# A change to a kernel

A Trainium2 kernel in raw Bass. Each change is traced through the code before it is run; then its result is given, and at the end why.

## The inputs

From the reference program:

~~~python
kernel_name = 'mk_conv_seq_d1_conv_nhwc64_566d78'
_drawn_inputs = setup_inputs
def setup_inputs(seed: int = 0):
    np.random.seed(seed)
    _w = jnp.asarray
    def _rec_inputs():
        import jax
        import jax.numpy as jnp
        _gk = jax.random.key(seed)
        x = 7.22e-05 + 1 * jax.random.normal(jax.random.fold_in(_gk, 1), (8, 128, 128, 64), jnp.float32)
        return x
    x = _rec_inputs()
    def _L0_conv_setup():
        import jax, jax.numpy as jnp
        import numpy as np
        KR = 3
        def _neighborhood(x):
            B, H, W, C = x.shape
            xp = jnp.pad(x, ((0, 0), (1, 1), (1, 1), (0, 0)))
            views = [xp[:, 1 + i:1 + i + H, 1 + j:1 + j + W, :] for i in (-1, 0, 1) for j in (-1, 0, 1)]
            return jnp.stack(views, axis=3)
        def _conv(x, w, b):
            return jax.lax.conv_general_dilated(x, w, window_strides=(1, 1), padding='SAME', dimension_numbers=('NHWC', 'HWIO', 'NHWC')) + b
        key = jax.random.key(seed)
        ks = jax.random.split(key, 10)
        B, H, W, D = (8, 128, 128, 64)
        g = lambda k, shape, fan: jax.random.normal(k, shape, jnp.float32) * np.float32(1.0 / np.sqrt(fan))
        return {'x': jax.random.normal(ks[0], (B, H, W, D), jnp.float32), 'Q_P': g(ks[1], (D, D), D), 'K_P': g(ks[2], (D, D), D), 'V_P': g(ks[3], (D, D), D), 'ff1_kernel': g(ks[4], (3, 3, D, D), 9 * D), 'ff1_bias': jax.random.normal(ks[5], (D,), jnp.float32) * 0.01, 'ff2_kernel': g(ks[6], (3, 3, D, 2 * D), 9 * D), 'ff2_bias': jax.random.normal(ks[7], (2 * D,), jnp.float32) * 0.01, 'ff3_kernel': g(ks[8], (3, 3, 2 * D, D), 9 * 2 * D), 'ff3_bias': jax.random.normal(ks[9], (D,), jnp.float32) * 0.01}
    _L0_conv_all = _L0_conv_setup()
    _L0_conv_in = {k: v for k, v in _L0_conv_all.items() if k in ('Q_P', 'K_P', 'V_P', 'ff1_kernel', 'ff1_bias', 'ff2_kernel', 'ff2_bias', 'ff3_kernel', 'ff3_bias', )}
    del _L0_conv_all
    return {
        "x": x,
        "L0_conv_Q_P": _L0_conv_in["Q_P"],
        "L0_conv_K_P": _L0_conv_in["K_P"],
        "L0_conv_V_P": _L0_conv_in["V_P"],
        "L0_conv_ff1_kernel": _L0_conv_in["ff1_kernel"],
        "L0_conv_ff1_bias": _L0_conv_in["ff1_bias"],
        "L0_conv_ff2_kernel": _L0_conv_in["ff2_kernel"],
        "L0_conv_ff2_bias": _L0_conv_in["ff2_bias"],
        "L0_conv_ff3_kernel": _L0_conv_in["ff3_kernel"],
        "L0_conv_ff3_bias": _L0_conv_in["ff3_bias"],
    }
def setup_inputs(seed=0):
    import zlib
    import numpy as np
    out = dict(_drawn_inputs(seed))
    spreads = {}
    factors = {'L0_conv_ff1_bias': 21.716, 'L0_conv_ff2_bias': 8.0, 'L0_conv_ff3_bias': 8.0}
    for name, (base, spread) in spreads.items():
        noise = np.random.default_rng([zlib.crc32(name.encode()), seed]).standard_normal(out[name].shape)
        drawn = base * np.exp(spread * noise) if base else spread * noise
        out[name] = jnp.asarray(drawn.astype(out[name].dtype))
    for name, factor in factors.items():
        out[name] = (out[name] * factor).astype(out[name].dtype)
    return out
~~~

## The kernel

This version passes the check below. Parts that the changes do not touch are left out, as marked.

~~~python
from contextlib import ExitStack
import concourse.bass as bass
from concourse import mybir
import numpy as np
F32 = mybir.dt.float32
F32R = mybir.dt.float32r
BF16 = mybir.dt.bfloat16
ALU = mybir.AluOpType
ACT = mybir.ActivationFunctionType
AX_X = mybir.AxisListType.X
IMAGES, H, W, C = 8, 128, 128, 64
PAIRS = IMAGES // 2
BAND = 8
# ... lines 14 to 16 left out
PATCH = 8
HALO = PATCH + 2
KEYS = HALO * HALO
PATCHES = W // PATCH
GROUP = 4
GROUPS = PATCHES // GROUP
HALF = PATCHES // 2
WP = W + 2
WT = W // 2
RP = BAND // 2
# ... lines 27 to 32 stand in the diff
LOWER, UPPER = slice(0, C), slice(C, 128)
STREAMS = (2, 1, 0, 3)
PARTS = (slice(1, 3), slice(0, 4, 3))
# ... lines 36 to 42 left out
V, MIX, ASK = 1, 2, 3
# ... lines 44 to 53 left out
def build(nc, x_bands, x_keys, qt2, kt, vbd, w1, w2, w3, b1, b2, b3, window, eye, eye16, out):
    with ExitStack() as ctx:
# ... lines 56 to 59 left out
        def sem(name):
            return ctx.enter_context(nc.semaphore(name))
# ... lines 62 to 65 left out
        w1f = [sb(f"w1f{i}", [128, 4, 2, 128], F32) for i in range(2)]
        w2h = sb("w2h", [128, 4, 4, 128], F32R)
        w2l = sb("w2l", [128, 4, 4, 128], F32R)
        w3f = sb("w3f", [128, 4, 4, 128], F32)
# ... lines 70 to 76 left out
        xc = sb("xc", [128, HALO, WP], F32)
        xs = sb("xs", [128, BAND, W // 2], F32)
        xk = sb("xk", [KEYS, PATCHES, 128], F32)
# ... lines 80 to 82 left out
        expsum = sb("expsum", [128, GROUPS, GROUP], F32)
        expinv = sb("expinv", [128, GROUPS, GROUP], F32)
# ... lines 85 to 90 left out
        m2_sb = sb("m2_sb", [128, 2, RP, 2, WT], F32)
        size = RP * 2 * W
        work = sb("work", [128, 6 * size], F32)
        sums = [work[:, n * size:(n + 1) * size].rearrange("c (s i w) -> c s i w", s=RP, i=2) for n in range(4)]
        sums1 = work[:, 0:size].rearrange("c (n s i w) -> c n s i w", n=2, s=RP, i=2)
        du = work[:, 4 * size:6 * size].rearrange("c (s m i w) -> c s m i w", s=RP, m=4, i=2)
        dt = sb("dt", [128, RP + 1, 4, 2, WT], F32)
        duh = sb("duh", [128, RP + 1, 4, 2, WT], F32R)
# ... lines 99 to 104 stand in the diff
        for slots in (2, 2, 4, 4):
            n = slots * 3 * 128
            raws.append(work[:, at:at + n].rearrange("c (s t n) -> c s t n", s=slots, t=3))
            at += n
        half1 = work[:, at:at + 512].rearrange("c (i s n) -> c i s n", i=2, s=2)
        half2, half3 = (work[:, at + n:at + n + 512].rearrange("c (s n) -> c s n", s=4) for n in (512, 1024))
        w2_mid = dodd[:].rearrange("c s m i w -> c (s m i w)")[:, 0:1024].rearrange("c (m s n) -> c m s n", m=2, s=4)
# ... lines 112 to 118 stand in the diff
        const_in = sem("const_in")
        w1_in = sem("w1_in")
        w2_in = sem("w2_in")
        w3_in = sem("w3_in")
# ... lines 123 to 129 stand in the diff
        qk_ready = sem("qk_ready")
# ... lines 131 to 136 stand in the diff
        r_ready = sem("r_ready")
        scores_done = sem("scores_done")
        max_done = sem("max_done")
# ... lines 140 to 143 left out
        probt_ready = sem("probt_ready")
        mixed = sem("mixed")
        y_ready = sem("y_ready")
        t_ready = sem("t_ready")
        tile_done = sem("tile_done")
        half_done = sem("half_done")
        conv1_done = sem("conv1_done")
        phase_begun = sem("phase_begun")
# ... lines 152 to 154 left out
        relu_done = sem("relu_done")
# ... lines 156 to 184 left out
        def act_reads(G, which, behind=0):
            return G * ACT_READS + (which + 1 + ACT_READS - ACT_READS * behind - (1 if G is FINAL else 0))
        def middle_read(G, which, behind=0):
            n = {CONV1: 1, CONV3: 3, ODD: 5, EVEN: 6}[which]
            return G * DVE_READS + (n + DVE_READS - DVE_READS * behind - (2 if G is FINAL else 0))
        def outer_read(G, which, behind=0):
            n = {CONV1: 2, CONV3: 4, ODD: 7, EVEN: 8}[which]
            return G * DVE_READS + (n + DVE_READS - DVE_READS * behind - (2 if G is FINAL else 0))
        def relus(G, which, behind=0):
            return G * RELUS + ({CONV1: 1, ODD: 2, EVEN: 3}[which] - RELUS * behind)
        def parts(G, part, behind=0):
# ... lines 196 to 198 left out
        def split_weights(engine, wait, raw, wh, wl, mid, half, stage):
            g0, g1, g2 = (raw[:, :, t] for t in range(3))
            engine.tensor_tensor(half, g0, g2, ALU.add).then_inc(stage, 1)
            wait(stage, 1)
            engine.tensor_tensor(mid[:, 0], half, g1, ALU.add)
            engine.tensor_tensor(mid[:, 1], half, g1, ALU.subtract).then_inc(stage, 1)
            wait(stage, 2)
            engine.tensor_scalar(mid, mid, 0.5, None, ALU.mult)
            engine.tensor_scalar(g2, g2, -1.0, None, ALU.mult).then_inc(stage, 1)
            wait(stage, 3)
            streams = ((0, g0), (1, mid[:, 0]), (2, mid[:, 1]), (3, g2))
            for m, g in streams:
                last = engine.tensor_copy(wh[:, m], g)
            last.then_inc(stage, 1)
            wait(stage, 4)
            for m, g in streams:
                last = engine.tensor_tensor(wl[:, m], g, wh[:, m].bitcast(F32), ALU.subtract)
            return last
        def whole_weights(engine, wait, raw, wf, half, stage):
            g0, g1, g2 = (raw[:, :, t] for t in range(3))
            engine.tensor_tensor(half, g0, g2, ALU.add).then_inc(stage, 1)
            wait(stage, 1)
            engine.tensor_tensor(wf[:, 1], half, g1, ALU.add)
            engine.tensor_tensor(wf[:, 2], half, g1, ALU.subtract).then_inc(stage, 1)
            wait(stage, 2)
            engine.tensor_copy(wf[:, 0], g0)
            engine.tensor_scalar(wf[:, 3], g2, -1.0, None, ALU.mult)
            return engine.tensor_scalar(wf[:, 1:3], wf[:, 1:3], 0.5, None, ALU.mult)
        @block.sync
        def _(sp):
            for dst, src in ((qt_sb, qt2), (kt_sb, kt), (v_sb, vbd), (window_sb, window), (eye_sb, eye),
                             (eye16_sb, eye16)):
# ... lines 231 to 239 stand in the diff
                sp.dma_start(xk[:], x_keys[b]).then_inc(xk_in, 16)
            def load_xr(b):
                for i in range(2):
                    for odd, rows in ((i, LOWER), (1 - i, UPPER)):
                        sp.dma_start(xr[rows, :, i],
                                     x_bands[b][i * C:i * C + C, 1 + odd:1 + BAND:2, 1:1 + W]).then_inc(xr_in, 16)
            def keep(to, at, par, lo):
                for i, rows, image in ((0, FULL, FULL), (1, LOWER, UPPER), (1, UPPER, LOWER)):
                    sp.dma_start(kept[rows, to, at:at + 2, i],
                                 tf[image, par, lo:lo + 2, i, 1:1 + W]).then_inc(carried, 16)
            def keep_first(to, par):
                keep(to, 2, par, 0)
            def keep_last(to, par):
                keep(to, 0, par, 2)
            load_xc(0)
            load_xs(0)
# ... lines 256 to 277 stand in the diff
                sp.wait_ge(out_ready, G + 1)
                first = (G + p) * RP
                if k == 1:
                    to = slots[:, bass.ds(first - RP, 12)].rearrange("c (n s) i w -> c n s i w", s=6)[:, :, 0:2]
                    sp.dma_start(to, sums[CONV3].rearrange("c (n s) i w -> c n s i w", n=2)).then_inc(sent, 16)
                else:
                    sp.dma_start(slots[:, bass.ds(first, hi - lo)], sums[CONV3][:, lo:hi]).then_inc(sent, 16)
            def step(G, p, k, b, par, att):
                if att >= V:
                    sp.wait_ge(t_ready, b * 2 + 2)
                    load_xr(b + 1)
                if att >= ASK:
                    sp.wait_ge(scores_done, b * 8 + 24)
                    load_xs(b + 3)
                    load_xc(b + 3)
                sp.wait_ge(conv1_done, G * 8 + 8)
                sp.dma_start(dt[:, 0:1], dt[:, RP:RP + 1]).then_inc(t_kept, 16)
                if att >= MIX:
                    sp.wait_ge(mixed, b * 2 + 4)
                    load_xk(b + 2)
                sp.wait_ge(tile_done, filled(G, CONV3, 3))
                sp.dma_start(dodd[:, 0:2], dodd[:, RP:RP + 2]).then_inc(v_kept, 16)
                sp.dma_start(deven[:, 0:1], deven[:, RP:RP + 1]).then_inc(v_kept, 16)
                if p is not None:
                    store(G, p, k)
                else:
                    sp.wait_ge(out_ready, G + 1)
                if k != DRAIN:
                    keep_last(k % 2, k % 2)
                if att >= V:
                    keep_first(k % 2, par)
                sp.wait_ge(tile_done, filled(G, EVEN, 3))
                for t in (duh, dul):
                    sp.dma_start(t[:, 0:1].bitcast(F32), t[:, RP:RP + 1].bitcast(F32)).then_inc(u_kept, 16)
            schedule(sp, step)
            store(FINAL, PAIRS - 1, LAST)
            sp.wait_ge(sent, 16 * (FINAL + 2))
            sp.wait_ge(t_kept, 16 * (FINAL + 1))
            sp.wait_ge(u_kept, 32 * (FINAL + 1))
# ... lines 317 to 331 stand in the diff
                        to = (UPPER if rows is LOWER else LOWER) if swap else rows
                        bank = r_banks[to, n].rearrange("c (a r s) -> c a r s", r=PATCH, s=PATCH)
                        nc.tensor.matmul(bank, qk[rows],
                                         band[rows].rearrange("c r (a s) -> c a r s", s=PATCH),
                                         start=True, stop=True).then_inc(done, 1)
            banks = [[both[:, n, 0:GROUP * KEYS].rearrange("q (a n) -> q a n", n=KEYS) for n in range(2)]
                     for both in score_banks]
            def masks(half):
                mask = window_sb[:].rearrange("q (o n) -> q o n", o=1).broadcast_to([128, GROUP, KEYS])
                for n, swap in ((0, False), (1, True)):
# ... lines 342 to 348 stand in the diff
                        for rows in (LOWER, UPPER):
                            to = (UPPER if rows is LOWER else LOWER) if swap else rows
                            mm = nc.tensor.matmul(banks[half][n][to, a], rq[rows, patch],
                                                  xc[rows, :, patch * PATCH:patch * PATCH + HALO],
                                                  start=False, stop=a == GROUP - 1)
                            if a == GROUP - 1:
                                mm.then_inc(scores_done, 1)
            def turn(b, half):
                for a in range(HALF):
                    for n, rows in enumerate((LOWER, UPPER)):
                        last = nc.tensor.transpose(score_banks[half][0:KEYS, n, a * C:(a + 1) * C],
# ... lines 360 to 381 stand in the diff
                lo, hi = pairs1(k)
                if k == 0 and rows is not FULL:
                    lo = 1
                bank = conv_banks[:, i if m in (1, 2) else 2 + i]
                mm = nc.tensor.matmul(bank[(LOWER, UPPER)[o], n * 256 + lo * 64:n * 256 + hi * 64],
                                      w1f[i][rows, m, s, o * C:o * C + C], dt[rows, lo + s:hi + s, m, i],
# ... lines 388 to 390 left out
            def wholes(k, outer, first, ahead=None):
                for n, m in enumerate((0, 3) if outer else (2, 1)):
                    for i in range(2):
                        if ahead and n == i == 1:
                            ahead()
                        for o in ((0,) if k == DRAIN else (0, 1)):
                            tap1(k, i, m, n, FULL, o, o, first and n == 0, n == 1 and (k == DRAIN or not first))
            def quarters(k, outer, first):
                for n, m in enumerate((0, 3) if outer else (2, 1)):
                    for i, rows, o in ((0, LOWER, 0), (0, UPPER, 1), (1, UPPER, 0), (1, LOWER, 1)):
                        if o == 1 or k != DRAIN:
                            tap1(k, i, m, n, rows, o, 1 - o, n == 0 and (first or k == DRAIN), n == 1 and not first)
            def conv3_tile(G, k, j, ahead=None):
                if j == 0:
                    pe.wait_ge(dve_read, middle_read(RUN, EVEN) if G is FINAL else middle_read(G, CONV1))
# ... lines 406 to 409 left out
                bank = conv_banks[:, bank_of(CONV3, j)]
# ... lines 411 to 429 left out
                tap(1, 3, False, True).then_inc(tile_done, 1)
# ... lines 431 to 442 left out
            def begin2(G, k, j, b, att):
# ... lines 444 to 449 left out
                elif j == 2:
                    if att == ASK:
                        pe.wait_ge(probt_ready, b * 2 + 5)
                    elif att == MIX:
                        pe.wait_ge(y_ready, b * 2 + 4)
                    pe.wait_ge(du_high, G * 2 + 2)
                elif j == 3:
                    if att == ASK:
                        pe.wait_ge(probt_ready, b * 2 + 6)
                    elif att:
                        pe.wait_ge(t_ready, b * 2 + 2)
# ... lines 461 to 471 left out
            def end2(G, k, j, ahead=None):
# ... lines 473 to 478 left out
                odd.then_inc(tile_done, 1)
                even.then_inc(tile_done, 1)
            pe.wait_ge(const_in, 16 * 9)
            nc.tensor.matmul(near_banks[:, 0, 0:C], qt_sb[:], kt_sb[:], start=True, stop=True).then_inc(qk_done, 1)
# ... lines 483 to 518 stand in the diff
                    pe.wait_ge(dve_read, middle_read(G, EVEN))
                    if att:
                        pe.wait_ge(dt_done, b * 2 + 2)
                    else:
                        pe.wait_ge(t_kept, G * 16 + 32)
                    if att == ASK:
                        await_r(b + 3)
            def await_v(G, b, att):
                if att:
                    pe.wait_ge(dve_read, outer_read(G, EVEN, 1))
                    pe.wait_ge(y_ready, b * 2 + 2)
                if att == ASK:
                    pe.wait_ge(r_ready, b * 2 + 6)
            def await_turn(b):
                pe.wait_ge(y_ready, b * 2 + 4)
                pe.wait_ge(prob_ready, b * GROUPS + 3 * GROUPS)
            def values_and_scores(b, att):
                if att:
                    v_product(b)
                if att == ASK:
                    masks(0)
                    scores(b + 2, 0)
                    pe.wait_ge(t_ready, b * 2 + 2)
                    pe.sem_inc(phase_begun)
                    masks(1)
                    scores(b + 2, 1)
# ... lines 545 to 551 stand in the diff
                    wholes(k, True, True)
                    quarters(k, True, False)
                else:
                    quarters(k, False, True)
                    wholes(k, False, False, lambda: await_v(G, b, att))
                    if att:
                        v_product(b)
                    quarters(k, True, True)
                    if att == ASK:
                        masks(0)
                        scores(b + 2, 0)
                        pe.wait_ge(t_ready, b * 2 + 2)
                        pe.sem_inc(phase_begun)
# ... lines 565 to 579 stand in the diff
                begin2(G, k, 0, b, att)
                go_on2(G, k, 0)
                begin2(G, k, 1, b, att)
# ... lines 583 to 589 left out
                end2(G, k, 2)
                end2(G, k, 3, lambda: await_next(G, b, att))
            def pair(g0, last=False):
# ... lines 593 to 599 stand in the diff
            pair(RUN - BANDS, True)
            for n, att in enumerate((MIX, V, 0)):
                step(RUN - 3 + n, 2, RUN - 2 + n, att)
            step(RUN, DRAIN, RUN, 0)
            for j in range(4):
                conv3_tile(FINAL, LAST, j)
        @block.scalar
        def _(act):
            def exps(b, g):
                act.wait_ge(max_done, b * GROUPS + (g + 1))
                for a in range(GROUP):
                    last = nc.scalar.activation(prob[:, g, a], score_banks[g // 2][:, g % 2, a * KEYS:(a + 1) * KEYS],
# ... lines 612 to 621 stand in the diff
                               r_banks[:, half].rearrange("c (a n) -> c a n", n=C)).then_inc(r_ready, 1)
            def keep_turned(b, half):
                act.wait_ge(turned, b * 4 + (2 * half + 2))
                nc.scalar.copy(probt[:, half],
                               score_banks[half][0:KEYS].rearrange("n i (a q) -> n i a q", q=C)).then_inc(probt_ready, 1)
# ... lines 627 to 633 left out
            def keep_m2(G, k, which):
                lo, hi = pairs(which, k)
                act.wait_ge(tile_done, filled(G, which, 0))
                if which == CONV3:
                    act.wait_ge(dve_read, middle_read(RUN, EVEN) if G is FINAL else middle_read(G, EVEN, 1))
                else:
                    act.wait_ge(dve_read, middle_read(G, CONV1 if which == ODD else CONV3))
                bank = (conv_banks[:, 0] if which == CONV3 else conv2_bank(which, 0)).rearrange("c (s i w) -> c s i w",
                                                                                                i=2, w=WT)
                nc.scalar.copy(m2_sb[:, which % 2, lo:hi], bank[:, lo:hi]).then_inc(act_read, 1)
            def relu_conv1(G, k):
# ... lines 645 to 647 left out
                to = relued[CONV1]
# ... lines 649 to 654 left out
            def relu_conv2(G, k, which, behind=0):
# ... lines 656 to 658 left out
                to = relued[which]
                if k == DRAIN and which == EVEN:
                    nc.scalar.copy(to[:, 1, :, 1:1 + W], zeros[:, 0])
                nc.scalar.activation(to[:, lo:hi, :, 1:1 + W], sums[which][:, lo:hi], ACT.Relu,
                                     bias=bias[:, 1:2]).then_inc(relu_done, 1)
            def u_high(G, k, part):
                act.wait_ge(d_done[CONV1], parts(G, part))
                if part == 0:
                    act.wait_ge(u_kept, G * 32 + 32)
                streams, n = PARTS[part], new_slots(CONV1, k)
# ... lines 669 to 684 stand in the diff
                    keep_r(b + 2, 0)
                if p is not None:
                    relu_conv2(G, None, ODD, 1)
                if att == ASK:
                    keep_r(b + 2, 1)
# ... lines 690 to 695 stand in the diff
                if att == ASK:
                    exps(b + 2, 1)
                keep_m2(G, k, CONV3)
                if att == ASK:
                    exps(b + 2, 2)
                u_high(G, k, 0)
                if att == ASK:
# ... lines 703 to 718 left out
        def _(dve):
            def max_scores(b, g):
                dve.wait_ge(scores_done, b * 8 + (4 * (g // 2) + 4))
                nc.vector.tensor_reduce(negmax[:, g],
                                        score_banks[g // 2][:, g % 2, 0:GROUP * KEYS].rearrange("q (a n) -> q a n",
                                                                                                n=KEYS),
                                        AX_X, ALU.max, negate=True).then_inc(max_done, 1)
            def scale(b, g):
                dve.wait_ge(exp_done, b * GROUPS + (g + 1))
                nc.vector.reciprocal(expinv[:, g], expsum[:, g]).then_inc(inv_done, 1)
# ... lines 729 to 742 stand in the diff
                lo, hi = pairs3(k)
                dve.wait_ge(dve_read, outer_read(G, CONV3))
                dve.wait_ge(carried, carries(k, b))
# ... lines 746 to 748 left out
            def transform(to, src, slots, part, done):
                if part == 0:
                    x1, x2 = (src[:, 0:slots, :, c:c + W - 1:2] for c in (1, 2))
                    nc.vector.tensor_tensor(to[:, 0:slots, 2], x2, x1, ALU.subtract)
                    nc.vector.tensor_tensor(to[:, 0:slots, 1], x1, x2, ALU.add).then_inc(done, 1)
# ... lines 754 to 757 left out
            def t_inputs(G, b, par, part):
                if part == 0:
                    dve.wait_ge(t_ready, b * 2 + 2)
                    if G is not None:
                        dve.wait_ge(t_kept, G * 16 + 32)
                    else:
                        dve.wait_ge(pool_zeroed, 1)
# ... lines 765 to 770 left out
            def middle(G, k, which):
                lo, hi = pairs(which, k)
                bank = (conv_banks[:, 1] if which == CONV3 else conv2_bank(which, 1)).rearrange("c (s i w) -> c s i w",
# ... lines 774 to 777 left out
                dve.wait_ge(tile_done, filled(G, which, 1))
# ... lines 779 to 787 left out
            def middle1(G, k):
                lo, hi = pairs1(k)
                m1 = conv_banks[:, 0:2, 256 + lo * 64:256 + hi * 64].rearrange("c i (s w) -> c s i w", w=WT)
                m2 = m2_sb[:, 0, lo:hi]
                dve.wait_ge(act_read, act_reads(G, CONV1))
                dve.wait_ge(conv1_done, G * 8 + 4)
                nc.vector.tensor_tensor(sums1[:, 0, lo:hi], m1, m2, ALU.add)
                nc.vector.tensor_tensor(sums1[:, 1, lo:hi], m1, m2, ALU.subtract).then_inc(dve_read, 1)
            def outer1(G, k):
                dve.wait_ge(conv1_done, G * 8 + 8)
                dve.wait_ge(dve_read, middle_read(G, CONV1))
                if k != DRAIN:
                    m03 = conv_banks[:, 2:4].rearrange("c i (s w) -> c s i w", w=WT)
                    both = sums1.rearrange("c n s i w -> c (n s) i w")
                    nc.vector.tensor_tensor(both, m03, both, ALU.add).then_inc(dve_read, 1)
                else:
                    lo, hi = pairs1(k)
                    for n in range(2):
                        m = conv_banks[:, 2:4, n * 256 + lo * 64:n * 256 + hi * 64]
                        last = nc.vector.tensor_tensor(sums1[:, n, lo:hi], m.rearrange("c i (s w) -> c s i w", w=WT),
                                                       sums1[:, n, lo:hi], ALU.add)
                    last.then_inc(dve_read, 1)
            def outer3(G, k):
                lo, hi = pairs3(k)
                dve.wait_ge(tile_done, filled(G, CONV3, 3))
                dve.wait_ge(dve_read, middle_read(G, CONV3))
                for n in range(2):
                    m = conv_banks[:, bank_of(CONV3, 2 + n)].rearrange("c (s i w) -> c s i w", i=2, w=WT)[:, lo:hi]
                    o = sums[CONV3][:, lo:hi, :, n::2]
                    last = nc.vector.tensor_tensor(o, m, o, ALU.add)
                last.then_inc(dve_read, 1)
            def outer(G, k, which, behind=0):
                lo, hi = pairs(which, k)
                m03 = side_banks[:, which == EVEN::2, lo * 128:hi * 128]
                both = sums[which][:, lo:hi].rearrange("c s i (w n) -> c n (s i w)", n=2)
                dve.wait_ge(tile_done, filled(G, which, 3) if not behind else G * FILLS + (fill_of(which, 3) + 1 - FILLS))
                dve.wait_ge(dve_read, middle_read(G, which, behind))
                nc.vector.tensor_tensor(both, m03, both, ALU.add).then_inc(dve_read, 1)
# ... lines 826 to 831 left out
            for c in (0, WP - 1):
                for t in relued.values():
                    nc.vector.memset(t[:, :, :, c:c + 1], 0.0)
                for i in range(2):
                    nc.vector.memset(tf[:, i, :, :, c:c + 1], 0.0)
# ... lines 837 to 883 stand in the diff
                    scale(b + 2, 0)
                middle(G, k, CONV3)
                if att == ASK:
                    scale(b + 2, 1)
                u_low(G, k, 0)
                if att == ASK:
                    scale(b + 2, 2)
# ... lines 891 to 910 left out
        def _(pool):
# ... lines 912 to 917 left out
            for t in (dodd, deven):
                nc.gpsimd.memset(t[:], 0.0)
            for i, (credit, n) in enumerate((
                    (act_read, ACT_READS), (dve_read, DVE_READS), (d_done[CONV1], 2), (d_done[ODD], 2),
# ... lines 922 to 928 stand in the diff
    given = {n.removeprefix("L0_conv_"): np.asarray(a) for n, a in inputs.items()}
    f32 = np.float32
    padded = np.zeros((PAIRS, 2, H + 2, WP, C), f32)
    padded[:, :, 1:-1, 1:-1] = given["x"].reshape(2, PAIRS, H, W, C).swapaxes(0, 1)
    x_bands = np.zeros((LOADS, 128, HALO, WP), f32)
    x_keys = np.zeros((LOADS, HALO, HALO, PATCHES, 2, C), f32)
# ... lines 935 to 944 left out
    w2 = np.zeros((128, 4, 3, 128), f32)
# ... lines 946 to 986 left out
    for name, a in data.items():
        arrays[name] = np.ascontiguousarray(a)
        args.append(nc.dram_tensor(name, a.shape, mybir.dt.from_np(a.dtype), kind="ExternalInput").ap())
# ... lines 990 to 994 left out
~~~

## The check

Each version is built for the chip and then run in the instruction-level simulator with its race detector on. The run must end, and the outputs must be finite and agree with the reference within bounds. A version can fail by a data race, a semaphore race, a deadlock, NaN or inf, wrong values, a read of memory that it has not written, or a refusal by the build. The simulator fills memory that was never written with NaN and refuses most reads of bytes that still belong to an earlier tile.

## Change 1, to the kernel above

~~~diff
--- before.py
+++ after.py
@@ -27,6 +27,7 @@
 RUN = PAIRS * BANDS
 LOADS = RUN + 1
 FINAL = RUN + 1
+FIRST = 0
 DRAIN, LAST = BANDS, BANDS + 1
 NEG = -3.0e38
 FULL = slice(0, 128)
@@ -99,6 +100,11 @@
         dul = sb("dul", [128, RP + 1, 4, 2, WT], F32R)
         dodd = sb("dodd", [128, RP + 2, 4, 2, WT], F32)
         deven = sb("deven", [128, RP + 1, 4, 2, WT], F32)
+        xc_of, xs_of = [xc], [xs]
+        for t, lo in ((deven, 1), (dodd, 2)):
+            flat = t[:, lo:lo + RP].rearrange("c s m i w -> c (s m i w)")
+            xc_of.append(flat[:, 0:HALO * WP].rearrange("c (r w) -> c r w", w=WP))
+            xs_of.append(flat[:, HALO * WP:HALO * WP + BAND * W // 2].rearrange("c (r w) -> c r w", w=W // 2))
         d_new = {CONV1: du, ODD: dodd[:, 2:RP + 2], EVEN: deven[:, 1:RP + 1]}
         at = 0
         raws = []
@@ -112,7 +118,7 @@
         conv_banks = pb("conv_banks", [128, 4, 512])
         side_banks = pb("side_banks", [128, 4, 512])
         near_banks, far_banks = side_banks[:, 0:2], side_banks[:, 2:4]
-        r_banks = conv_banks[:, 2:4]
+        r_banks, first_banks = conv_banks[:, 2:4], conv_banks[:, 0:2]
         score_banks = (near_banks, far_banks)
         def conv2_bank(which, j):
             return (conv_banks if j < 2 else side_banks)[:, bank_of(which, j % 2)]
@@ -123,7 +129,9 @@
         w1_stage = [sem(f"w1{i}_stage") for i in range(2)]
         w2_stage = sem("w2_stage")
         w3_stage = sem("w3_stage")
-        w_ready = sem("w_ready")
+        w1_ready = sem("w1_ready")
+        w2_ready = sem("w2_ready")
+        w3_ready = sem("w3_ready")
         zeroed = sem("zeroed")
         pool_zeroed = sem("pool_zeroed")
         qk_done = sem("qk_done")
@@ -131,6 +139,7 @@
         xc_in = sem("xc_in")
         xk_in = sem("xk_in")
         xr_in = sem("xr_in")
+        early_in = [sem(f"early{b}_in") for b in (1, 2)]
         r_done = [sem(f"r{i}_done") for i in range(2)]
         xs_in = sem("xs_in")
         v_done = sem("v_done")
@@ -231,9 +240,9 @@
                 sp.dma_start(dst[:], src).then_inc(const_in, 16)
             for i, src in enumerate((b1, b2, b3)):
                 sp.dma_start(bias[:, i:i + 1], src).then_inc(const_in, 16)
-            def load_xc(b):
+            def load_xc(b, xc=xc, xc_in=xc_in):
                 sp.dma_start(xc[:], x_bands[b]).then_inc(xc_in, 16)
-            def load_xs(b):
+            def load_xs(b, xs=xs, xs_in=xs_in):
                 for rows, image in ((LOWER, UPPER), (UPPER, LOWER)):
                     sp.dma_start(xs[rows], x_bands[b][image, 1:1 + BAND, 1 + W // 2:1 + W]).then_inc(xs_in, 16)
             def load_xk(b):
@@ -256,22 +265,25 @@
             sp.dma_start(raws[0], w1).then_inc(w1_in, 16)
             for rows, other in ((LOWER, UPPER), (UPPER, LOWER)):
                 sp.dma_start(raws[1][rows], w1[other]).then_inc(w1_in, 16)
+            sp.wait_ge(pool_zeroed, 1)
+            load_xs(1, xs_of[1], early_in[0])
+            load_xc(1, xc_of[1], early_in[0])
             load_xk(0)
-            sp.dma_start(raws[2], w2).then_inc(w2_in, 16)
             load_xr(0)
             sp.dma_start(raws[3], w3).then_inc(w3_in, 16)
-            for b in range(2):
-                sp.wait_ge(scores_done, b * 8 + 8)
-                load_xs(b + 1)
-                load_xc(b + 1)
-                sp.wait_ge(mixed, b * 2 + 2)
-                load_xk(b + 1)
+            load_xs(2, xs_of[2], early_in[1])
+            load_xc(2, xc_of[2], early_in[1])
+            sp.dma_start(raws[2], w2).then_inc(w2_in, 16)
+            sp.wait_ge(scores_done, 8)
+            load_xs(3)
+            load_xc(3)
+            sp.wait_ge(mixed, 2)
+            load_xk(1)
             sp.wait_ge(t_ready, 2)
             load_xr(1)
             keep_first(1, 0)
-            sp.wait_ge(scores_done, 24)
-            load_xs(3)
-            load_xc(3)
+            sp.wait_ge(mixed, 4)
+            load_xk(2)
             slots = out.rearrange("c g s i w -> c (g s) i w")
             def store(G, p, k):
                 lo, hi = pairs3(k)
@@ -317,15 +329,15 @@
             sp.wait_ge(v_kept, 32 * FINAL)
             sp.wait_ge(carried, 48 * 2 * RUN)
             sp.wait_ge(xk_in, 16 * LOADS)
-            sp.wait_ge(xs_in, 32 * LOADS)
+            sp.wait_ge(xs_in, 32 * (LOADS - 2))
             sp.wait_ge(xr_in, 64 * LOADS)
-            sp.wait_ge(xc_in, 16 * LOADS)
+            sp.wait_ge(xc_in, 16 * (LOADS - 2))
         @block.tensor
         def _(pe):
             def await_r(b):
-                pe.wait_ge(xc_in, b * 16 + 16)
-                pe.wait_ge(xs_in, b * 32 + 32)
-            def r_product(b):
+                pe.wait_ge(xc_in, b * 16 - 16)
+                pe.wait_ge(xs_in, b * 32 - 32)
+            def r_product(b, xc=xc, xs=xs):
                 near, far = xc[:, 1:1 + BAND, 1:65], xs[:]
                 for n, band, done, swap in ((0, near, r_done[0], False), (1, far, r_done[1], True)):
                     for rows in (LOWER, UPPER):
@@ -342,7 +354,7 @@
                     for rows in (LOWER, UPPER):
                         to = (UPPER if rows is LOWER else LOWER) if swap else rows
                         nc.tensor.matmul(banks[half][n][to], eye16_sb[rows, rows], mask[rows], start=True, stop=False)
-            def scores(b, half):
+            def scores(b, half, xc=xc):
                 for a in range(GROUP):
                     for n, swap in ((0, False), (1, True)):
                         patch = half * HALF + n * GROUP + a
@@ -360,22 +372,22 @@
                                                    prob[rows, 2 * half + a // GROUP, a % GROUP], eye_sb[rows, rows])
                         if a == HALF - 1:
                             last.then_inc(turned, 1)
-            def mix(b, half):
+            def mix(b, half, banks=near_banks):
                 if half == 0:
                     pe.wait_ge(xk_in, b * 16 + 16)
                 pe.wait_ge(probt_ready, b * 2 + (half + 1))
                 for a in range(HALF):
                     patch = half * HALF + a
                     for i, image in enumerate((LOWER, UPPER)):
-                        last = nc.tensor.matmul(near_banks[image, half, a * C:(a + 1) * C], xk[:, patch, image],
+                        last = nc.tensor.matmul(banks[image, half, a * C:(a + 1) * C], xk[:, patch, image],
                                                 probt[:, half, i if a < GROUP else 1 - i, a], start=True, stop=True)
                 last.then_inc(mixed, 1)
-            def v_product(b):
+            def v_product(b, banks=far_banks):
                 moving = y[:].rearrange("c a (r s) -> c a r s", s=PATCH)
                 for odd in range(2):
                     for i, image in ((1, UPPER), (0, LOWER)):
                         to = UPPER if odd != i else LOWER
-                        bank = far_banks[to, i].rearrange("c (a r s) -> c a r s", r=RP, s=PATCH)
+                        bank = banks[to, i].rearrange("c (a r s) -> c a r s", r=RP, s=PATCH)
                         mm = nc.tensor.matmul(bank, v_sb[image, image], moving[image, :, odd::2], start=True, stop=True)
                         mm.then_inc(v_done, 1)
             def tap1(k, i, m, n, rows, o, s, start, stop):
@@ -483,36 +495,40 @@
             pe.wait_ge(qk_ready, 1)
             pe.wait_ge(xc_in, 16)
             pe.wait_ge(xs_in, 32)
-            for b in range(3):
-                if b:
-                    await_r(b)
-                    pe.wait_ge(r_ready, b * 2)
-                    pe.sem_inc(phase_begun)
-                r_product(b)
-                if b:
-                    pe.wait_ge(probt_ready, b * 2)
-                    pe.sem_inc(phase_begun)
+            def masked_scores(b):
                 masks(0)
-                pe.wait_ge(r_ready, b * 2 + 1)
-                scores(b, 0)
+                scores(b, 0, xc_of[b])
                 masks(1)
-                pe.wait_ge(r_ready, b * 2 + 2)
-                scores(b, 1)
+                scores(b, 1, xc_of[b])
+            def turns(b):
                 for half in range(2):
                     pe.wait_ge(prob_ready, b * GROUPS + (2 * half + 2))
                     turn(b, half)
-                if b < 2:
-                    pe.wait_ge(probt_ready, b * 2 + 2)
-                    mix(b, 0)
-                    mix(b, 1)
-                    pe.wait_ge(y_ready, b * 2 + 2)
-                if b == 0:
-                    v_product(0)
-                    pe.wait_ge(t_ready, 2)
-            pe.wait_ge(w_ready, 3)
-            pe.wait_ge(pool_zeroed, 1)
-            pe.wait_ge(probt_ready, 6)
+            r_product(0, xc_of[0], xs_of[0])
+            pe.wait_ge(r_ready, 2)
+            masked_scores(0)
+            pe.wait_ge(early_in[0], 48)
+            r_product(1, xc_of[1], xs_of[1])
+            turns(0)
+            pe.wait_ge(probt_ready, 2)
+            mix(0, 0, first_banks)
+            mix(0, 1, first_banks)
+            pe.wait_ge(r_ready, 4)
+            masked_scores(1)
+            pe.wait_ge(y_ready, 2)
+            v_product(0, first_banks)
+            pe.wait_ge(early_in[1], 48)
+            r_product(2, xc_of[2], xs_of[2])
+            turns(1)
+            pe.wait_ge(probt_ready, 4)
+            pe.wait_ge(t_ready, 2)
+            mix(1, 0, first_banks)
+            mix(1, 1, first_banks)
+            pe.wait_ge(r_ready, 6)
+            masked_scores(2)
+            pe.wait_ge(w1_ready, 1)
             pe.wait_ge(dt_done, 2)
+            pe.wait_ge(y_ready, 4)
             await_r(3)
             def await_next(G, b, att):
                 if G is not RUN:
@@ -545,7 +561,17 @@
             def step(G, k, b, att):
                 if att == ASK:
                     r_product(b + 2)
-                if k in (0, DRAIN):
+                if G is FIRST:
+                    wholes(k, False, True)
+                    quarters(k, False, False)
+                    pe.wait_ge(r_ready, b * 2 + 6)
+                    wholes(k, True, True)
+                    quarters(k, True, False)
+                    turns(2)
+                    pe.wait_ge(y_ready, b * 2 + 2)
+                    pe.wait_ge(probt_ready, 6)
+                    values_and_scores(b, att)
+                elif k in (0, DRAIN):
                     wholes(k, False, True, lambda: await_v(G, b, att))
                     quarters(k, False, False)
                     values_and_scores(b, att)
@@ -565,15 +591,23 @@
                         masks(1)
                         scores(b + 2, 1)
                     wholes(k, True, False)
-                conv3_tile(G, k, 0)
-                conv3_tile(G, k, 1)
+                if G is not FIRST:
+                    conv3_tile(G, k, 0)
+                    conv3_tile(G, k, 1)
                 if att >= MIX:
                     if att == ASK:
                         pe.wait_ge(exp_done, b * GROUPS + (2 * GROUPS + 2))
                     mix(b + 1, 0)
                     mix(b + 1, 1)
-                conv3_tile(G, k, 2)
-                conv3_tile(G, k, 3, (lambda: await_turn(b)) if att == ASK else None)
+                if G is FIRST:
+                    pe.wait_ge(w2_ready, 1)
+                    pe.wait_ge(w3_ready, 1)
+                    for _ in range(4):
+                        pe.sem_inc(tile_done)
+                    await_turn(b)
+                else:
+                    conv3_tile(G, k, 2)
+                    conv3_tile(G, k, 3, (lambda: await_turn(b)) if att == ASK else None)
                 if att == ASK:
                     turn(b + 2, 0)
                     turn(b + 2, 1)
@@ -593,7 +627,7 @@
                 step(g0 + 1, 1, g0 + 2, ASK)
                 with pe.Fori(0, BANDS - 2 - (3 if last else 0)) as h:
                     step(g0 + h + 2, 2, g0 + h + 3, ASK)
-            step(0, 0, 1, ASK)
+            step(FIRST, 0, 1, ASK)
             for p in range(PAIRS - 1):
                 pair(p * BANDS)
                 step(p * BANDS + BANDS, 0, p * BANDS + (BANDS + 1), ASK)
@@ -612,10 +646,10 @@
                                                 ACT.Exp, bias=negmax[:, g, a:a + 1],
                                                 accum_out=expsum[:, g, a:a + 1])
                 last.then_inc(exp_done, 1)
-            def keep_y(b, half):
+            def keep_y(b, half, banks=near_banks):
                 act.wait_ge(mixed, b * 2 + (half + 1))
                 nc.scalar.copy(y[:, half * HALF:half * HALF + HALF],
-                               near_banks[:, half].rearrange("c (a n) -> c a n", n=C)).then_inc(y_ready, 1)
+                               banks[:, half].rearrange("c (a n) -> c a n", n=C)).then_inc(y_ready, 1)
             def keep_r(b, half):
                 act.wait_ge(r_done[half], b * 2 + 2)
                 nc.scalar.copy(rq[:, half * HALF:half * HALF + HALF],
@@ -669,16 +703,23 @@
                 nc.scalar.copy(duh[:, 1:n + 1, streams], du[:, 0:n, streams]).then_inc(du_high, 1)
             act.wait_ge(const_in, 16 * 9)
             act.wait_ge(zeroed, 1)
-            for b in range(3):
+            nc.scalar.copy(expinv[:, 0], expsum[:, 0])
+            def both(keep, b, *banks):
                 for half in range(2):
-                    keep_r(b, half)
-                for g in range(GROUPS):
-                    exps(b, g)
-                for half in range(2):
-                    keep_turned(b, half)
-                if b < 2:
-                    for half in range(2):
-                        keep_y(b, half)
+                    keep(b, half, *banks)
+            both(keep_r, 0)
+            for g in range(GROUPS):
+                exps(0, g)
+            both(keep_r, 1)
+            both(keep_turned, 0)
+            both(keep_y, 0, first_banks)
+            for g in range(GROUPS):
+                exps(1, g)
+            both(keep_r, 2)
+            both(keep_turned, 1)
+            both(keep_y, 1, first_banks)
+            for g in range(GROUPS):
+                exps(2, g)
             act.wait_ge(pool_zeroed, 1)
             def step(G, p, k, b, par, att):
                 if att == ASK:
@@ -690,6 +731,8 @@
                 if p is not None:
                     relu_conv2(G, None, EVEN, 1)
                 keep_u2(G, k)
+                if p is None:
+                    both(keep_turned, 2)
                 if att == ASK:
                     exps(b + 2, 0)
                 relu_conv1(G, k)
@@ -729,14 +772,14 @@
                 dve.wait_ge(inv_done, b * GROUPS + (g + 1))
                 inv = expinv[:, g].rearrange("q (a o) -> q a o", o=1).broadcast_to([128, GROUP, KEYS])
                 nc.vector.tensor_tensor(prob[:, g], prob[:, g], inv, ALU.mult).then_inc(prob_ready, 1)
-            def add_x(k, b, par, i):
+            def add_x(k, b, par, i, banks=far_banks):
                 if i == 1:
                     dve.wait_ge(v_done, b * 4 + 4)
                     dve.wait_ge(xr_in, b * 64 + 64)
                     if k is not None:
                         dve.wait_ge(carried, carries(k, b))
                 o = tf[:, par, :, i, 1:1 + W].rearrange("c r (a s) -> c r a s", s=PATCH)
-                v = far_banks[:, i].rearrange("c (a r s) -> c r a s", r=RP, s=PATCH)
+                v = banks[:, i].rearrange("c (a r s) -> c r a s", r=RP, s=PATCH)
                 x = xr[:, :, i].rearrange("c r (a s) -> c r a s", s=PATCH)
                 nc.vector.tensor_tensor(o, v, x, ALU.add).then_inc(t_ready, 1)
             def finish(G, k, b):
@@ -837,47 +880,54 @@
             nc.vector.memset(expsum[:], 0.0).then_inc(zeroed, 1)
             dve.wait_ge(qk_done, 1)
             nc.vector.tensor_copy(qk[:], near_banks[:, 0, 0:C]).then_inc(qk_ready, 1)
-            def attend(b):
-                for g in range(GROUPS):
-                    max_scores(b, g)
-                for g in range(GROUPS):
-                    scale(b, g)
-            attend(0)
+            for g in range(GROUPS):
+                max_scores(0, g)
             dve.wait_ge(w1_in, 48)
-            for i in range(2):
-                last = whole_weights(nc.vector, dve.wait_ge, raws[i], w1f[i], half1[:, i], w1_stage[i])
-            last.then_inc(w_ready, 1)
-            add_x(None, 0, 0, 1)
-            add_x(None, 0, 0, 0)
-            attend(1)
-            dve.wait_ge(w2_in, 16)
-            dve.wait_ge(pool_zeroed, 1)
-            split_weights(nc.vector, dve.wait_ge, raws[2], w2h, w2l, w2_mid, half2, w2_stage).then_inc(w_ready, 1)
-            attend(2)
-            dve.wait_ge(w_ready, 3)
+            whole_weights(nc.vector, dve.wait_ge, raws[0], w1f[0], half1[:, 0], w1_stage[0])
+            for g in range(GROUPS):
+                scale(0, g)
+            whole_weights(nc.vector, dve.wait_ge, raws[1], w1f[1], half1[:, 1], w1_stage[1]).then_inc(w1_ready, 1)
+            for g in range(GROUPS):
+                max_scores(1, g)
+            add_x(None, 0, 0, 1, first_banks)
+            add_x(None, 0, 0, 0, first_banks)
             for part in range(2):
                 t_inputs(None, 0, 0, part)
+            for g in range(GROUPS):
+                scale(1, g)
+            for g in range(GROUPS):
+                max_scores(2, g)
+            dve.wait_ge(w2_in, 16)
+            split_weights(nc.vector, dve.wait_ge, raws[2], w2h, w2l, w2_mid, half2, w2_stage).then_inc(w2_ready, 1)
+            for g in range(GROUPS):
+                scale(2, g)
             def step(G, p, k, b, par, att):
                 if p is not None:
                     outer(G, None, ODD, 1)
                     outer(G, None, EVEN, 1)
                     inputs(G, None, ODD, 0, 1)
                     inputs(G, None, ODD, 1, 1)
+                if p is None:
+                    middle1(G, k)
+                    outer1(G, k)
                 if att:
                     add_x(k, b, par, 1)
                     add_x(k, b, par, 0)
                 if p is not None:
                     inputs(G, None, EVEN, 0, 1)
-                middle1(G, k)
+                    middle1(G, k)
                 if att == ASK:
                     max_scores(b + 2, 0)
                     max_scores(b + 2, 1)
-                outer1(G, k)
+                if p is not None:
+                    outer1(G, k)
                 if att == ASK:
                     max_scores(b + 2, 2)
                     max_scores(b + 2, 3)
                 if p is not None:
                     inputs(G, None, EVEN, 1, 1)
+                if p is None:
+                    dve.wait_ge(w3_ready, 1)
                 inputs(G, k, CONV1, 0)
                 inputs(G, k, CONV1, 1)
                 if att == ASK:
@@ -922,7 +972,7 @@
                     (d_done[EVEN], 2), (sent, 32), (t_kept, 16), (u_kept, 32), (pool_zeroed, 1))):
                 nc.gpsimd.memset(credits[:, i:i + 1], 0.0).then_inc(credit, n)
             pool.wait_ge(w3_in, 16)
-            whole_weights(nc.gpsimd, pool.wait_ge, raws[3], w3f, half3, w3_stage).then_inc(w_ready, 1)
+            whole_weights(nc.gpsimd, pool.wait_ge, raws[3], w3f, half3, w3_stage).then_inc(w3_ready, 1)
 def kernel(**inputs):
     import concourse.bacc as bacc
     from concourse.bass_utils import run_bass_kernel_spmd
~~~

### Trace

1. The hunks, in order.
- `FIRST = 0` is added.
- `xc_of` and `xs_of` gain views inside `deven[:,1:5]` and `dodd[:,2:6]`.
- `first_banks = conv_banks[:, 0:2]` is added.
- `w_ready` splits into `w1_ready`, `w2_ready` and `w3_ready`, and `early_in[0..1]` is added.
- SP loads bands 1 and 2 early, then band 3 into `xc`/`xs`. Totals become `LOADS - 2`.
- PE: `await_r` counts drop, `r_product`, `scores`, `mix` and `v_product` take buffers, and the prologue is unrolled. Step FIRST skips conv3 and issues four `sem_inc(tile_done)`.
- ACT: a copy `expinv <- expsum` is added, the prologue is reordered, and `keep_turned(2)` moves into step 0.
- DVE: the prologue is reordered, and step 0 runs `middle1`/`outer1` before `add_x` and waits `w3_ready`.
- Pool increments `w3_ready`.

2. Do the borrowed views fit? One slot is 4*2*64 = 512 floats, so RP = 4 slots hold 2048. The views take 10*130 = 1300 plus 8*64 = 512, total 1812. `w2_mid` is `dodd` floats 0..1023, slots 0 and 1, and the `dodd` view starts at slot 2. They are disjoint, in bounds, and F32 like `xc`.

3. Who orders the Pool zero fill before those loads? Pool clears `dodd` and `deven` before the credits, and `pool_zeroed` is incremented by the last credit. SP now runs `sp.wait_ge(pool_zeroed, 1)` before `load_xs(1, ...)`. DVE lost its explicit wait before `split_weights`, but `t_inputs(None, 0, 0, 0)` comes earlier on DVE and contains `dve.wait_ge(pool_zeroed, 1)`.

4. Load counts. Each early band raises its own semaphore by 32 + 16 = 48, matching `pe.wait_ge(early_in[0], 48)`. The ordinary `xc_in` gets 16 for band 0 and 32 after band 3. `await_r(3)` waits 3*16-16 = 32, and `xs_in` 3*32-32 = 64. Band 4 gives 48 and 96, matching b = 4. The final waits match. Band 3 overwrites `xc`/`xs` only after `scores_done` 8: two halves of four increments, issued after `r_product(0)`. The TensorE page of the Trainium skill says matmuls complete in program order, so both readers are finished.

5. PSUM in the prologue. `r_product(1)` writes conv banks 2 and 3 after `r_ready` 2; `r_product(2)` follows `r_ready` 4; `r_product(3)` follows `r_ready` 6. `mix(0)` writes banks 0 and 1, and ACT `keep_y(0)` reads them. `v_product(0, first_banks)` waits `y_ready` 2, DVE `add_x` reads after `v_done` 4, and `mix(1)` waits `t_ready` 2. Conv1 then overwrites these banks after `y_ready` 4. `masked_scores(1)` comes after `probt_ready` 2, so ACT has read the turned data; `masked_scores(2)` comes after 4. No bank has two engines at once.

6. SBUF reuse. `rq` is rewritten by `keep_r(1)` after `r_done` from a product issued behind `scores(0)`. `probt` is rewritten after `turned` from `turns(1)`, behind `mix(0)`. `negmax` is rewritten after `scale(0)` waited for all four `exp_done`. `prob` and `expsum` are rewritten by `exps(1)` after `keep_turned(0)`, which implies all `prob_ready`. `y` is rewritten after `mixed`, behind `v_product(0)`.

7. The added ACT copy. It reads `expsum` after `zeroed`, so the bytes exist. It writes `expinv[:,0]`, which DVE rewrites only after `exp_done` 1, issued later on ACT's FIFO. The following `exps` writes `expsum` on that same queue, behind its wait for `max_done`; that follows `scores_done`, and PE's scores wait for `r_ready` 2, which `keep_r(0)` raises after the copy. This closes.

8. Prologue deadlock? DVE `max_scores(1)` needs `scores(1)`, which needs `prob_ready` 4 (from `scale(0)`, earlier on DVE), `keep_turned(0)` and `r_ready` 4, both before `exps(1)` on ACT. `mix(1)` needs `xk_in` 32; SP issues `load_xk(1)` after `mixed` 2. `max_scores(2)` needs `turns(1)`, hence `scale(1)`, which stands before it. `split_weights` waits only for a DMA. No cycle.

9. Step 0, weights. PE waits `w1_ready` 1, incremented after `raws[1]`; `w1f[0]` was finished earlier on DVE. `sums1` uses `work` 0..1023, over `raws[0]` and part of `raws[1]`, consumed by DVE already. `raws[3]` is 3072..4607 and `half3` 5632..6143; `du` is 4096..6143. Could `inputs(CONV1)` overwrite Pool's source? `dve.wait_ge(w3_ready, 1)` stands in front of it and of `middle(CONV3)`.

10. Step 0, order. PE does inner conv1, waits `r_ready` 8, does outer conv1, then `turns(2)` needs `prob_ready` 10 and 12 from DVE's prologue. ACT supplies `r_ready` 8 before `keep_u2` and reaches `keep_turned(2)` afterwards, giving `probt_ready` 6. DVE runs `middle1` and `outer1` before `add_x(1)`, and `v_product(1)` needs no DVE result of this step. `t_ready` 4 follows. `mix(2)` waits `exp_done` 14, that is `exps(3,1)`, which precedes `keep_m2` on ACT and needs no tile. No cycle shows; the body of `keep_u2` is left out.

11. The four bare increments. The PSUM page of the Trainium skill warns that a sequencer increment does not prove matmuls complete. Can ACT or DVE read banks still being written? `keep_m2(CONV3)` is preceded on ACT by `exps(3,1)`, and `middle` on DVE by `outer1`, which waited `conv1_done` 8. `exps(3,1)` needs `max_done` 14, from `max_scores(3,1)`, issued by DVE after `outer1` in step 0. Conv1 is therefore finished for both readers. Later writes to banks 0 to 3 are conv2's, and their waits in `begin2` are left out and unchanged. The increments precede every matmul increment of `tile_done`, so counts 1..4 have one source.

12. Are those banks readable and finite? `first_banks` and `r_banks` were filled over all 128 partitions and 512 columns. The step-0 result is not stored: `p` is None and SP only waits `out_ready`.

13. Does losing the zeros matter? SP copies `dodd[:,4:6]` to slots 0..1 and `deven[:,4]` to slot 0; these now hold input, not zeros. SP waits `tile_done` 4, which PE gives after `w2_ready`, so `w2_mid` is dead. Step 1 reads these slots with k = 1. At step 9 the same k = 1 code finds the previous image's rows there, so the new image cannot depend on zeros. The store at k = 1 separates slots 0,1 from 6,7; for the first pair 0,1 have no earlier image. The host line that drops them is left out. Values are finite. Step 1's rewrite of `dodd[2:]` follows `scores_done` 24 seen by `max_scores(2)`.

14. Removed `phase_begun` increments: no printed wait uses that semaphore. No printed line still uses `w_ready`.

15. No fault was found. The riskiest new access is the carry of input data out of `dodd`/`deven` into conv3's kept slots, closed by the k = 1 code that already meets a foreign image at step 9. Next is the bare `tile_done` increment, closed by `dve.wait_ge(conv1_done, G * 8 + 8)`. The forecast is a pass, with residual doubt in the omitted waits of `begin2`.

Verdict before the run: it passes the check (chance of passing: 80 in 100).

### Result

The version passed the check. It also gave the right result on a Trainium2 chip.

## Why change 1 passed

A near version failed with a data race:

~~~text
RaceCondition: Single-core race (core 0)
WRITE(work) without proper synchronization with prior op READ(work) which is Pool instruction #26, but this WRITE is only synchronized with Pool instructions through #22.
Prior Instruction I-8469 :  PL TensorTensor out=[dt.float32@w3f_set+1024:[[2048, 128], [1, 512]]] in=[dt.float32@work_set+5632:[[6144, 128], [1, 512]], dt.float32@work_set+3200:[[6144, 128], [384, 4], [1, 128]]] op=AluOpType.subtract  update:S[w3_stage]++1
[cut]
~~~

From that version to this one:

~~~diff
--- before.py
+++ after.py
@@ -130,5 +130,7 @@
         w2_stage = sem("w2_stage")
         w3_stage = sem("w3_stage")
-        w_ready = sem("w_ready")
+        w1_ready = sem("w1_ready")
+        w2_ready = sem("w2_ready")
+        w3_ready = sem("w3_ready")
         zeroed = sem("zeroed")
         pool_zeroed = sem("pool_zeroed")
@@ -525,5 +527,5 @@
             pe.wait_ge(r_ready, 6)
             masked_scores(2)
-            pe.wait_ge(w_ready, 1)
+            pe.wait_ge(w1_ready, 1)
             pe.wait_ge(dt_done, 2)
             pe.wait_ge(y_ready, 4)
@@ -599,5 +601,6 @@
                     mix(b + 1, 1)
                 if G is FIRST:
-                    pe.wait_ge(w_ready, 3)
+                    pe.wait_ge(w2_ready, 1)
+                    pe.wait_ge(w3_ready, 1)
                     for _ in range(4):
                         pe.sem_inc(tile_done)
@@ -884,5 +887,5 @@
             for g in range(GROUPS):
                 scale(0, g)
-            whole_weights(nc.vector, dve.wait_ge, raws[1], w1f[1], half1[:, 1], w1_stage[1]).then_inc(w_ready, 1)
+            whole_weights(nc.vector, dve.wait_ge, raws[1], w1f[1], half1[:, 1], w1_stage[1]).then_inc(w1_ready, 1)
             for g in range(GROUPS):
                 max_scores(1, g)
@@ -896,5 +899,5 @@
                 max_scores(2, g)
             dve.wait_ge(w2_in, 16)
-            split_weights(nc.vector, dve.wait_ge, raws[2], w2h, w2l, w2_mid, half2, w2_stage).then_inc(w_ready, 1)
+            split_weights(nc.vector, dve.wait_ge, raws[2], w2h, w2l, w2_mid, half2, w2_stage).then_inc(w2_ready, 1)
             for g in range(GROUPS):
                 scale(2, g)
@@ -924,4 +927,6 @@
                 if p is not None:
                     inputs(G, None, EVEN, 1, 1)
+                if p is None:
+                    dve.wait_ge(w3_ready, 1)
                 inputs(G, k, CONV1, 0)
                 inputs(G, k, CONV1, 1)
@@ -968,5 +973,5 @@
                 nc.gpsimd.memset(credits[:, i:i + 1], 0.0).then_inc(credit, n)
             pool.wait_ge(w3_in, 16)
-            whole_weights(nc.gpsimd, pool.wait_ge, raws[3], w3f, half3, w3_stage).then_inc(w_ready, 1)
+            whole_weights(nc.gpsimd, pool.wait_ge, raws[3], w3f, half3, w3_stage).then_inc(w3_ready, 1)
 def kernel(**inputs):
     import concourse.bacc as bacc
~~~

The weakest place is `work`, where Pool's third-kernel weights and DVE's `du` share bytes. `raws[3]` takes floats 3072 to 4607, `half3` 5632 to 6143, and `du` 4096 to 6143.

Pool reads `raws[3]` and `half3` inside `whole_weights`. DVE first fills `du` in step 0, in `inputs(G, k, CONV1, 0)`. The kernel before the change had `dve.wait_ge(w_ready, 3)` in the DVE prologue, which needed Pool's increment. The change removes it.

The line that replaces it is `dve.wait_ge(w3_ready, 1)`, ahead of those inputs, with `w3_ready` raised only by Pool's last instruction.

The near version lacks that wait. Its message names Pool's `subtract`, I-8469, reading `work_set+5632` and `work_set+3200`. These are `half3` and `g1` of `raws[3]` (3072 + 128). The writer was synchronized only through Pool #22, while the reader is #26. The printed part of the message does not name the writing instruction; it is likely the `du` write of `inputs`. PE's weight wait comes too late to help: it reaches DVE through `tile_done`, which `middle(G, k, CONV3)` awaits after the inputs.

The rule comes from the message: a write must be ordered after an earlier read of the same bytes on another engine. The overlap comes from the code. The chip run of this version was also right.

The trace in hindsight. Step 9 decided it: it recounted the overlap of `raws[3]`, `half3` and `du` and named the `w3_ready` wait, which the near run confirms. Step 15 nevertheless ranked another access as riskiest.

Step 8 says "`split_weights` waits only for a DMA". It also waits on `w2_stage` at 1 to 4, raised by its own instructions; the conclusion stands.

Step 13 says "At step 9 the same k = 1 code", repeated in step 15. With 128 rows in bands of 8 there are 16 bands, so that step is 17 (`g0 + 1` with g0 = 16). The definition of `BANDS` is left out.

Steps 10, 11 and 13 rested on left-out bodies: `keep_u2`, `begin2` and the host line. The passing result settles those doubts for this run.

To carry over. When a prologue wait on a shared readiness semaphore is removed, list each engine still reading a staging buffer that later work overlays. Check that a wait on that engine's own last increment stands before the first overlaying write.
